# A change to a kernel

A Trainium2 kernel in raw Bass. Each change is traced through the code before it is run; then its result is given, and at the end why.

## The inputs

From the reference program:

~~~python
kernel_name = 'mk_perceiver_d1_seqx_r2_40a6de'
~~~

The reference program's inputs, by name, type and shape:

~~~text
x: float32 [4, 128, 512]
ctx_1024: float32 [4, 2048, 512]
L0_xattn_Wq: float32 [512, 512]
L0_xattn_bq: float32 [512]
L0_xattn_Wk: float32 [512, 512]
L0_xattn_bk: float32 [512]
L0_xattn_Wv: float32 [512, 512]
L0_xattn_bv: float32 [512]
L0_xattn_Wo: float32 [512, 512]
L0_xattn_bo: float32 [512]
L0_attn_Wq: float32 [512, 512]
L0_attn_Wk: float32 [512, 512]
L0_attn_Wv: float32 [512, 512]
L0_attn_Eq: float32 [129, 32]
L0_attn_Ek: float32 [129, 32]
L0_attn_Ev: float32 [129, 32]
L0_ffn_Wq: float32 [512, 512]
L0_ffn_bq: float32 [512]
L0_ffn_Wk: float32 [512, 512]
L0_ffn_bk: float32 [512]
L0_ffn_Wv: float32 [512, 512]
L0_ffn_bv: float32 [512]
L0_ffn_Wp: float32 [512, 512]
L0_ffn_bp: float32 [512]
L0_ffn_Wr: float32 [15, 512]
L0_ffn_br: float32 [15]
L0_ffn_Ws: float32 [2, 512]
L0_ffn_bs: float32 [2]
L0_ffn_temperature: float32 [16, 1, 1]
L0_ffn_query_embedding: float32 [16, 1, 32]
~~~

## The kernel

This version passes the check below. Parts that the changes do not touch are left out, as marked.

~~~python
from contextlib import ExitStack
import concourse.bass as bass
import numpy as np
from concourse import mybir
F32 = mybir.dt.float32
F32R = mybir.dt.float32r
ACT = mybir.ActivationFunctionType
ALU = mybir.AluOpType
AX = mybir.AxisListType
P = 128
B = 4
D = 512
C = D // P
H = 16
HD = D // H
J = P // HD
G = B * C
SK = 2048
T = SK // P
NR = 15
NG = NR + 2
# ... lines 22 to 31 left out
SCALE = float(HD) ** -0.5
def program(nc, a, out):
    with ExitStack() as ctx:
        def sb(name, shape, dt=F32):
            return ctx.enter_context(nc.sbuf_tensor(name, shape, dt))
        def sem(name):
            return ctx.enter_context(nc.semaphore(name))
        x_res = sb("x_res", [P, B, D])
        with ExitStack() as first:
            q_t = first.enter_context(nc.sbuf_tensor("q_t", [P, C, D], F32))
            late = first.enter_context(nc.sbuf_tensor("late", [P, 2, D], F32))
            acc = first.enter_context(nc.sbuf_tensor("acc", [P, 2, D], F32))
            odd_hi = first.enter_context(nc.sbuf_tensor("odd_hi", [P, C, D], F32R))
            odd_lo = first.enter_context(nc.sbuf_tensor("odd_lo", [P, C, D], F32R))
        blocks = sb("blocks", [P, G, J, P])
        with ExitStack() as head:
            head.enter_context(nc.sbuf_tensor("head_raw", [P, B * H, P], F32))
            wq_hi = head.enter_context(nc.sbuf_tensor("wq_hi", [P, C, D], F32R))
            wq_lo = head.enter_context(nc.sbuf_tensor("wq_lo", [P, C, D], F32R))
            xq_hi = head.enter_context(nc.sbuf_tensor("xq_hi", [P, C, D], F32R))
            xq_lo = head.enter_context(nc.sbuf_tensor("xq_lo", [P, C, D], F32R))
        s_buf = sb("s_buf", [P, 2, B * H, P])
        raw = sb("raw", [P, C, D])
        x_hi = sb("x_hi", [P, C, D], F32R)
        x_lo = sb("x_lo", [P, C, D], F32R)
        w_hi = sb("w_hi", [P, 2, C, D], F32R)
        w_lo = sb("w_lo", [P, 2, C, D], F32R)
        k_t = sb("k_t", [P, C, D])
        v_buf = sb("v_buf", [P, 2, B, D])
        extra = sb("extra", [P, 4096])
        bv_all = extra[:, 512:1024]
        bo_all = extra[:, 1024:1536]
        raw_odd = extra[:, 2048:4096].rearrange("p (c n) -> p c n", c=C)
        ev_rel = extra[:, :].rearrange("p (l d) -> p l d", d=HD)
        bias3 = extra[:, 0:3 * D].rearrange("p (n e) -> p n e", n=3)
        ident = sb("ident", [P, P])
        m_all = sb("m_all", [P, P])
        r_all = sb("r_all", [P, P])
        tab = sb("tab", [P, 3, 2 * P])
        cols = sb("cols", [P, 4, C])
        q_add = sb("q_add", [P, C])
        stats = sb("stats", [P, B, 6])
        mean_var = sb("mean_var", [P, B, 2])
        rstd = sb("rstd", [P, B])
        temp = sb("temp", [P, H + C])
        soft = sb("soft", [P, 3, H + C])
# ... lines 78 to 84 stand in the diff
        eps = gtmp[:, 0, 7:8]
        top8 = sb("top8", [P, B, 8])
        ps = ctx.enter_context(nc.psum_tensor("ps", [P, 8, 512], F32))
        def half(n, lo, hi):
            return s_buf[:, n, lo:hi, :].rearrange("p (c a) q -> p c (a q)", a=4)
        pieces = s_buf[:, :, :, :].rearrange("p n (e a) q -> p n e (a q)", e=8)
        ctx_parts = ((x_hi, x_lo), (odd_hi, odd_lo))
        def v_of(t):
            return v_buf[:, t % 2]
        projections = []
        for n in range(C * T + 3):
            if n < C * T:
                projections.append(("K",) + divmod(n, C))
            if n >= 3:
                projections.append(("V",) + divmod(n - 3, B))
        def k_step(t, i):
            return projections.index(("K", t, i))
        def v_step(t, b):
            return projections.index(("V", t, b))
        POOL_PIECES = 6
        def raw_of(t):
            return raw_odd if t % 2 else raw[:]
        def weight_raw(n):
            return raw_odd if n == 1 else raw[:]
        def k_bank(t, i):
            return 6 if t == 0 and i % 2 else 4
        def v_bank(t, b):
            if (t, b) == (0, 0) or (t == T - 1 and b in (1, 3)):
                return 4
            return 6 if t == 0 or (t, b) == (1, 0) else 0
        OUT_BANKS = (4, 5, 0, 1)
        THIRD_BANKS = (7, 4, 5, 6)
        LN_BANKS = (2, 3, 6, 7)
        def av_bank(t, w):
# ... lines 119 to 131 left out
        q_lb = k_t[:, :, :].rearrange("p h (l b) -> p h l b", b=B)
        def q_rows(hg):
            spare, at = (extra, B * ROWS) if hg < 2 else (flat, 6 * B * ROWS)
            return spare[:, at + hg % 2 * D:at + hg % 2 * D + D]
        def k_rows(hg):
            return v_buf[:, 1, hg, :]
        def by_row(t):
            return t.rearrange("p l b -> p b l")
        scratch = nc.dram_tensor("rel_scratch", (2, C, LG * GROUP), F32, kind="Internal").ap()
        ring = blocks[:, :].rearrange("p g j q -> p (g j q)")
        flat = s_buf[:, :, :, :].rearrange("p n h q -> p (n h q)")
        def staged(n):
            base = (n + 2) % SLOTS * 2 * ROWS
            return ring[:, base:base + 2 * ROWS].rearrange("p (g j w) -> p g j w", g=2, j=J)
        def slot_landed(engine, *slots):
            for slot in slots:
                n = (slot - 2) % SLOTS
                engine.wait_ge(s[f"rel_out_{n}"], 16 * len(range(n, NROUND, SLOTS)))
        def rows_of(t):
            return t.rearrange("p (b r) -> p b r", b=B)
        def rk_part(u):
            return rows_of(flat[:, u * B * ROWS:(u + 1) * B * ROWS])
        def rq_part(u):
            slot = u % 3
            if slot == 2:
                return rows_of(extra[:, 0:B * ROWS])
            return rows_of(flat[:, (C + slot) * B * ROWS:(C + slot + 1) * B * ROWS])
        def heads(t):
            return t.rearrange("p b (j w) -> p b j w", j=J)[:, :, :, 0:P]
        lg_all = flat[:, 0:G * ROWS].rearrange("p (u b j w) -> p u b j w", u=C, b=B, j=J)[:, :, :, :, 0:P]
        def lg(u):
            return flat[:, u * B * ROWS:(u + 1) * B * ROWS].rearrange("p (n w) -> p n w", w=WIN)[:, :, 0:P]
        ev_rows = v_buf[:, 1]
        def per_head(t, b):
            return t[:, :].rearrange("p (c b j o) -> p b c j o", c=C, b=B, o=1)[:, b].broadcast_to([P, C, J, HD])
        def by_head(t):
            return t.rearrange("p (c j d) -> p c j d", c=C, j=J)
# ... lines 169 to 175 stand in the diff
        def probs_t(u):
            return blocks[:, u * B:(u + 1) * B]
        names = """x_in_0 x_in_1 x_in_2 x_in_3 wq_in wk_in wv_in cols_in bv_in bo_in tab_in ctx_in_0 ctx_in_1 ctx_hi ctx_lo wq_split xq_split wkv_hi wkv_lo wraw_in wodd_in wsplit_hi wsplit_lo wo_lo wq2_lo
            tab_mul ones_done pos_psum pos_done x_hi_done x_lo_done small_in
            ident_done stats_done mv_done eps_done std_done rstd_done ln_done tr_done q_psum qadd_done qblk_done xb_done
            kv_psum kv_evac v_ready s_psum s_evac max_done m_steps m_done sub_dve sub_pool exp_done
            sum_done z_steps r_done attn_dve attn_pool av_first av_done late_evac acc_done
            wo_psum x1_done
            zero_done ev_in kf_evac kr_evac qr_evac q2_psum q2_evac k2_psum v2_psum v2_evac rel_psum rq_evac rk_evac
            rel_out_0 rel_out_1 rel_out_2 rel_out_3 rel_out_4 rel_out_5
            rq_in_0 rq_in_1 rq_in_2 rq_in_3 rk_in_0 rk_in_1 rk_in_2 rk_in_3
            lg_psum lg_done max2 sub2 exp2 sum2 rinv2
            at_psum at_done v2_dve av2 av2_evac av2_t av2_mul av2_done ev2 ev_t ev_mul x2_psum x2_done
            soft_dve soft_act
# ... lines 190 to 196 stand in the diff
                   ("Wq3", "q2_psum", C), ("Wk3", "v2_psum", B), ("Wv3", "q3_psum", B), ("Wp3", "k3_psum", C)]
        @block.sync
        def _(sp):
            def load(dst, src, name):
                sp.dma_start(dst, src).then_inc(s[name], 16)
            for b in range(B):
                load(x_res[:, b, :], a["x"][b], f"x_in_{b}")
            load(wq_raw, a["Wq1"], "wq_in")
            load(cols[:], a["cols"], "cols_in")
            load(wk_raw, a["Wk1"], "wk_in")
            load(raw[:], a["ctxT"][0], "ctx_in_0")
            load(tab[:, :, 0:2 * P - 1], a["RelTab"], "tab_in")
            load(wv_raw, a["Wv1"], "wv_in")
            load(bv_all, a["bv1"].partition_broadcast(P), "bv_in")
            load(bo_all, a["bo1"].partition_broadcast(P), "bo_in")
            def ctx_load(t):
                if t >= 2:
                    sp.wait_ge(s["ctx_hi"], C * (t - 1))
                    sp.wait_ge(s["ctx_lo"], C * (t - 1))
                load(raw_of(t), a["ctxT"][t], f"ctx_in_{t % 2}")
            ctx_load(1)
            load(temp[:, 0:H], a["temp"].partition_broadcast(P), "small_in")
            load(temp[:, H:H + C], a["temp_rows"], "small_in")
            load(w_gate[:], a["Wg"], "small_in")
            load(b_gate[:], a["bg"].partition_broadcast(P), "small_in")
            for t in range(2, T):
                ctx_load(t)
            def weight_load(n):
                if n < 2:
                    sp.wait_ge(s["ctx_hi"], C * (T - 1 + n))
                    sp.wait_ge(s["ctx_lo"], C * (T - 1 + n))
                else:
                    sp.wait_ge(s["wo_lo" if n == 2 else "wsplit_lo"], C if n == 2 else n - 1)
# ... lines 230 to 265 left out
            load(bias3, a["bias3"].rearrange("(o n) e -> o n e", o=1).broadcast_to([P, 3, D]), "b3_in")
            weight_load(6)
            weight_load(7)
            for b in range(B):
                sp.wait_ge(s["fin_done"], b + 1)
                sp.dma_start(out[b], x_res[:, b, :]).then_inc(s["out_done"], 16)
            sp.wait_ge(s["out_done"], 16 * B)
        @block.tensor
        def _(pe):
            mm = nc.tensor.matmul
            PARTS = ((0, 0), (0, 1), (1, 0))
            x_parts, w_parts = (x_hi, x_lo), (w_hi, w_lo)
            def transposes(y, k, b):
                pe.wait_ge(s["ln_done"], B * k + b + 1)
                for c in range(C):
                    last = nc.tensor.transpose(ps[:, ln_bank(k, b), c * P:(c + 1) * P], y[:, b, c * P:(c + 1) * P], ident[:])
                last.then_inc(s["tr_done"], 1)
            def proj_t(slot, bank, done, hg, low_ready=None, x_parts=x_parts):
                for n, (u, v) in enumerate(PARTS):
                    if n == 2 and low_ready is not None:
                        pe.wait_ge(s[low_ready[0]], low_ready[1])
                    for c in range(C):
                        last = mm(ps[:, bank, :], w_parts[v][:, slot, c, hg * P:(hg + 1) * P], x_parts[u][:, c, :],
                                  start=n + c == 0, stop=n == 2 and c == C - 1)
                last.then_inc(done, 1)
            def proj_half(slot, bank, done, hg, k):
                terms = [(u, v, c) for u, v in PARTS for c in range(C)]
                for u, v, c in terms[6 * k:6 * k + 6]:
                    last = mm(ps[:, bank, :], w_parts[v][:, slot, c, hg * P:(hg + 1) * P], x_parts[u][:, c, :],
                              start=(u, v, c) == terms[0], stop=(u, v, c) == terms[-1], skip_group_check=True)
                if k == 1:
                    last.then_inc(done, 1)
            def proj_n(slot, bank, done, b, x_parts=x_parts, low_ready=None):
                for n, (u, v) in enumerate(PARTS):
                    if n == 2 and low_ready is not None:
                        pe.wait_ge(s[low_ready[0]], low_ready[1])
                    for c in range(C):
                        last = mm(ps[:, bank, :], x_parts[u][:, c, b * P:(b + 1) * P], w_parts[v][:, slot, c, :],
                                  start=n + c == 0, stop=n == 2 and c == C - 1)
                last.then_inc(done, 1)
            def residual_in(b):
# ... lines 307 to 311 left out
                mm(ps[:, OUT_BANKS[b], :], ident[:], x_res[:, b, :], start=True, stop=False, skip_group_check=True)
            def out_term(b, c, u, v, last):
                return mm(ps[:, OUT_BANKS[b], :], ctx_parts[1][u][:, c, b * P:(b + 1) * P], w_parts[v][:, 0, c, :],
                          start=False, stop=last, skip_group_check=True)
# ... lines 316 to 332 left out
            def out_proj(slot, bank, done, b, x_parts=x_parts, low_ready=None):
                for n, (u, v) in enumerate(PARTS):
                    if n == 2 and low_ready is not None:
                        pe.wait_ge(s[low_ready], b + 1)
                    for c in range(C):
                        last = mm(ps[:, bank, :], x_parts[u][:, b, c * P:(c + 1) * P], w_parts[v][:, slot, c, :],
# ... lines 339 to 368 left out
            def score(t, w):
# ... lines 370 to 377 left out
                for b in range(B):
                    for j in range(J):
                        rows, keys = slice(j * HD, (j + 1) * HD), slice(b * P, (b + 1) * P)
                        pair = ps[:, j, :].rearrange("p (i q v) -> p i q v", i=2, v=2)[:, b // 2, :, b % 2]
                        last = mm(pair, k_t[rows, w, keys], q_t[rows, w, keys], start=True, stop=True, skip_group_check=True)
                last.then_inc(s["s_psum"], 1)
            def attend(t, w):
# ... lines 385 to 403 left out
                for b in range(B):
                    for j in range(J):
                        h = w * J + j
                        last = mm(ps[j * HD:(j + 1) * HD, bank, b * P:(b + 1) * P], v_of(t)[:, b, h * HD:(h + 1) * HD],
                                  probs[:, j, b // 2, :, b % 2], start=b == 0 and (opens or t == 0),
                                  stop=opens or t == T - 1, skip_group_check=True)
# ... lines 410 to 412 left out
            def keep_warm(bank, n):
                for _ in range(n):
                    mm(ps[:, bank, 0:P], ident[:], ident[:], start=True, stop=True, skip_group_check=True)
# ... lines 416 to 422 left out
            for w_part in (wq_hi, wq_lo):
                if w_part is wq_lo:
                    pe.wait_ge(s["wq_split"], 3)
                for hg in range(C):
                    for c in range(C):
                        mm(ps[:, hg, :], w_part[:, c, hg * P:(hg + 1) * P], xq_hi[:, c, :],
                           start=w_part is wq_hi and c == 0, stop=False, skip_group_check=True)
            pe.wait_ge(s["xq_split"], B)
            for hg in range(C):
                for c in range(C):
                    last = mm(ps[:, hg, :], wq_hi[:, c, hg * P:(hg + 1) * P], xq_lo[:, c, :],
                              start=False, stop=c == C - 1, skip_group_check=True)
# ... lines 435 to 437 left out
            mm(ps[:, 5, 0:2 * P - 1], r_all[0:HD, :], pos_w[0:HD, 0:2 * P - 1], start=True,
               stop=True).then_inc(s["pos_psum"], 1)
            def gather(w):
# ... lines 441 to 443 left out
                mm(ps[:, w, :], ident[:], acc[:, w - 2, :], start=True, stop=False, skip_group_check=True)
# ... lines 445 to 500 left out
            def relative(n):
# ... lines 502 to 511 left out
                for g in (2 * part, 2 * part + 1):
                    for j in range(J):
                        rows = slice(j * HD, (j + 1) * HD)
                        group = rows_lb[rows, hg, g * LB:(g + 1) * LB, :].rearrange("p l b -> p (l b)")
                        window = P - LB * (g + 1)
                        last = mm(ps[:, j, g % 2 * WIN:(g % 2 + 1) * WIN], group, tab[rows, table, window:window + WIN],
                                  start=True, stop=True, skip_group_check=True)
# ... lines 519 to 527 left out
            def logits(u):
# ... lines 529 to 533 left out
                for j in (0, 2, 3, 1):
                    if u == 0 and j == 1:
                        pe.wait_ge(s["qr_evac"], C)
                    for b in range(B):
                        mm(ps[:, 4 + j, b * P:(b + 1) * P], heads(rq_part(u))[:, b, j, :], ident[:],
                           start=b == 0, stop=False, is_transpose=True, skip_group_check=True)
                for b in range(B):
                    for j in range(J):
                        rows = slice(j * HD, (j + 1) * HD)
                        last = mm(ps[:, 4 + j, b * P:(b + 1) * P], q_rows(u)[rows, b * P:(b + 1) * P],
                                  k_rows(u)[rows, b * P:(b + 1) * P], start=False, stop=True, skip_group_check=True)
                last.then_inc(s["lg_psum"], 1)
            def attention_t(u, batches=range(B)):
# ... lines 547 to 555 left out
                for b in batches:
# ... lines 557 to 562 left out
                    for j in range(J):
                        last = nc.tensor.transpose(ps[:, base + b, j * P:(j + 1) * P], lg_all[:, u, b, j, :], ident[:])
# ... lines 565 to 590 left out
            def attend2(hg):
                for b in range(B):
                    if hg == C - 1:
                        pe.wait_ge(s["at_done"], 3 * B + b + 1)
                    for j in range(J):
                        part = slice((hg * J + j) * HD, (hg * J + j + 1) * HD)
                        last = mm(ps[j * HD:(j + 1) * HD, b, hg * P:(hg + 1) * P], v_buf[:, 1, b, part],
                                  probs_t(hg)[:, b, j, :], start=hg == 0, stop=hg == C - 1, skip_group_check=True)
# ... lines 599 to 608 left out
            def attended_t(b):
                pe.wait_ge(s["av2_evac"], b + 1)
                for hg in range(C):
                    last = mm(ps[:, b, hg * P:(hg + 1) * P], k_t[:, b, hg * P:(hg + 1) * P], ident[:],
                              start=hg == 0, stop=False, is_transpose=True, skip_group_check=True)
                last.then_inc(s["av2_t"], 1)
            pe.wait_ge(s["ev_in"], 16)
            for bank in range(4):
# ... lines 617 to 619 left out
                for n in range(8):
                    for i in range(4):
                        l = i * HD + bank * 8 + n
                        last = mm(ps[i * HD:(i + 1) * HD, 4 + bank, n * 64:(n + 1) * 64], ev_rel[:, l, :],
                                  blocks[:, :, :, l].rearrange("p (u b) j -> p b u j", u=C), start=n == 0, stop=n == 7,
                                  skip_group_check=True)
                last.then_inc(s["ev2"], 1)
            def queries3(b):
                if b == 0:
                    weight_ready(4)
                for n, (u, v) in enumerate(PARTS):
# ... lines 631 to 636 left out
                            transposes(y_ln, 2, b + 1)
                        pe.wait_ge(s["x_lo_done"], 2 * C + b + 1)
                    for c in range(C):
                        last = mm(ps[:, THIRD_BANKS[b], :], x_parts[u][:, c, b * P:(b + 1) * P], w_parts[v][:, 0, c, :],
                                  start=n + c == 0, stop=n == 2 and c == C - 1, skip_group_check=True)
                last.then_inc(s["q3_psum"], 1)
            def table_values(b):
                pe.wait_ge(s["av2_done"], b + 1)
                pe.wait_ge(s["ev_mul"], b + 1)
                mm(ps[:, b, :], ident[:], ev_rows[:, b, :], start=False, stop=True,
                   skip_group_check=True).then_inc(s["x2_psum"], 1)
            def add_zeros(n):
                for _ in range(n):
                    mm(ps[:, B - 1, 0:P], m_all[:], ident[:], start=False, stop=False, skip_group_check=True)
            pe.wait_ge(s["zero_done"], 1)
            pe.wait_ge(s["av2_done"], B)
            add_zeros(12)
            table_values(0)
            add_zeros(5)
            table_values(1)
            table_values(2)
            pe.wait_ge(s["ev_t"], B)
            transposes(y_ln, 2, 0)
            table_values(B - 1)
            for b in range(B):
                queries3(b)
            def keys3(hg):
                if hg == 0:
                    weight_ready(5)
                pe.wait_ge(s["q3_bias"], hg + 1)
                proj_t(1, THIRD_BANKS[hg], s["k3_psum"], hg)
            def values3(b):
                if b == 0:
                    weight_ready(6)
# ... lines 671 to 681 stand in the diff
                    pe.wait_ge(s["q3t_dve"], 2)
                else:
                    pe.wait_ge(s["sub3"], u)
                pe.wait_ge(s["k3_evac"], u + 1)
                for b in range(B):
                    for j in range(J):
                        rows = slice(j * HD, (j + 1) * HD)
                        cols_b = slice(b * P, (b + 1) * P)
                        last = mm(ps[:, j, cols_b], q3_t[rows, u, cols_b], k_t[rows, u, cols_b], start=True, stop=True,
                                  skip_group_check=True)
                last.then_inc(s["lg3_psum"], 1)
            def attention3_t(u, batches=range(B)):
                pe.wait_ge(s["exp3"], u + 1)
                for b in batches:
                    if u == 0:
                        pe.wait_ge(s["v3_done"], b + 1)
                    else:
                        pe.wait_ge(s["at3_done"], B * (u - 1) + b + 1)
                    for j in range(J):
                        last = nc.tensor.transpose(ps[:, THIRD_BANKS[b], j * P:(j + 1) * P], lg3(u)[:, b * J + j, :], ident[:])
                    last.then_inc(s["at3_psum"], 1)
            def values3_sum(u):
                if u == 0:
                    pe.wait_ge(s["v3_done"], B)
                    pe.wait_ge(s["sub3"], C)
                pe.wait_ge(s["at3_done"], B * (u + 1))
                for b in range(B):
                    for j in range(J):
                        h = u * J + j
                        last = mm(ps[j * HD:(j + 1) * HD, b, u * P:(u + 1) * P], v_buf[:, 1, b, h * HD:(h + 1) * HD],
# ... lines 712 to 723 stand in the diff
                pe.wait_ge(s["ot3_hi"], b + 1)
                out_proj(1, b, s["y_psum"], b, low_ready="ot3_lo")
            keys3(0)
            keys3(1)
            queries3_t()
            keys3(2)
            logits3(0)
            keys3(3)
            values3(0)
            logits3(1)
            values3(1)
            values3(2)
            logits3(2)
            values3(3)
            attention3_t(0, range(B - 1))
            logits3(3)
            attention3_t(0, range(B - 1, B))
            attention3_t(1)
            attention3_t(2)
            values3_sum(0)
            values3_sum(1)
            attention3_t(3)
            values3_sum(2)
            values3_sum(3)
            for b in range(B):
                pe.wait_ge(s["r3_done"], b + 2)
                for hg in range(C):
                    last = nc.tensor.transpose(ps[:, THIRD_BANKS[b], hg * P:(hg + 1) * P], v_buf[:, 0, b, hg * P:(hg + 1) * P],
# ... lines 752 to 763 stand in the diff
        def _(act):
            copy = nc.scalar.copy
            def ln_std(k, b):
                act.wait_ge(s["mv_done"], B * k + b + 1)
                nc.scalar.activation(rstd[:, b:b + 1], mean_var[:, b, 1:2], ACT.Sqrt, bias=eps).then_inc(s["std_done"], 1)
            def weight_hi(n):
                if n == 1:
                    act.wait_ge(s["wodd_in"], 16)
                else:
                    act.wait_ge(s["wraw_in"], 16 * max(n, 1))
                act.wait_ge(s[WEIGHTS[n][1]], WEIGHTS[n][2])
                copy(w_hi[:, n % 2], weight_raw(n)).then_inc(s["wsplit_hi"], 1)
            def ctx_split(t, b):
                if b == 0:
                    act.wait_ge(s[f"ctx_in_{t % 2}"], 16 * (t // 2) + 16)
                if t >= 2:
                    act.wait_ge(s["kv_psum"], v_step(t - 2, b) + 1)
                rows = slice(b * P, (b + 1) * P)
                copy(ctx_parts[t % 2][0][:, :, rows], raw_of(t)[:, :, rows]).then_inc(s["ctx_hi"], 1)
            def k_copy(t, i):
                act.wait_ge(s["kv_psum"], k_step(t, i) + 1)
                if t > 0:
                    act.wait_ge(s["s_psum"], C * (t - 1) + i + 1)
                nc.scalar.activation(k_t[:, i, :], ps[:, k_bank(t, i), :], ACT.Identity,
                                     bias=cols[:, 1, i:i + 1]).then_inc(s["kv_evac"], 1)
            def v_copy(t, b):
                act.wait_ge(s["kv_psum"], v_step(t, b) + 1)
                if t >= 2 and b == 0:
                    act.wait_ge(s["av_first"], t - 1)
                elif t >= 2:
                    act.wait_ge(s["av_done"], C * (t - 1))
                copy(v_of(t)[:, b, :], ps[:, v_bank(t, b), :]).then_inc(s["kv_evac"], 1)
            def s_copy(t, w):
# ... lines 797 to 927 left out
            def exp2(u):
# ... lines 929 to 932 left out
                for b in range(B):
                    if b % 2 == 0:
                        act.wait_ge(s["sub2"], C + b // 2)
                    for n in range(b * J, b * J + J):
                        last = nc.scalar.activation(lg(u)[:, n, :], lg(u)[:, n, :], ACT.Exp, scale=SCALE,
                                                    bias=rmax[:, u * H + n:u * H + n + 1])
# ... lines 939 to 967 left out
            for b in range(B):
                act.wait_ge(s["av2"], b + 1)
                copy(k_t[:, b, :], ps[:, b, :]).then_inc(s["av2_evac"], 1)
# ... lines 971 to 983 left out
            def keys3(hg):
                act.wait_ge(s["k3_psum"], hg + 1)
                nc.scalar.activation(k_t[:, hg, :], ps[:, THIRD_BANKS[hg], :], ACT.Identity,
                                     bias=cols[:, 2, hg:hg + 1]).then_inc(s["k3_evac"], 1)
            def queries3_t(hg):
                act.wait_ge(s["q3t_psum"], hg + 1)
                nc.scalar.activation(q3_t[:, hg, :], ps[:, hg, :], ACT.Identity,
                                     bias=cols[:, 3, hg:hg + 1]).then_inc(s["q3t_act"], 1)
            def exp3(u):
# ... lines 993 to 996 left out
                for n in range(H):
                    last = nc.scalar.activation(lg3(u)[:, n, :], lg3(u)[:, n, :], ACT.Exp, scale=SCALE,
                                                accum_out=rsum[:, u * H + n:u * H + n + 1])
                last.then_inc(s["exp3"], 1)
            def at3_copy(u):
                for b in range(B):
                    act.wait_ge(s["at3_psum"], B * u + b + 1)
                    copy(probs_t(u)[:, b], ps[:, THIRD_BANKS[b], :].rearrange("p (j q) -> p j q", j=J)).then_inc(s["at3_done"], 1)
# ... lines 1005 to 1025 left out
            for b in range(B):
                act.wait_ge(s["av3"], b + 1)
                copy(k_t[:, b, :], ps[:, b, :]).then_inc(s["ot3_evac"], 1)
            for b in range(B):
                act.wait_ge(s["ot3_done"], b + 1)
                copy(x_hi[:, b, :], k_t[:, b, :]).then_inc(s["ot3_hi"], 1)
            act.wait_ge(s["g_sub"], 2)
            nc.scalar.activation(gate[:], gate[:], ACT.Exp).then_inc(s["g_exp"], 1)
        @block.gpsimd
        def _(pool):
            pool.memset(ident[:], 0.0).then_inc(s["ident_done"], 1)
            pool.wait_ge(s["ident_done"], 1)
            pool.affine_select(out=ident[:], in_=ident[:], compare_op=ALU.not_equal, fill=1.0, base=0,
# ... lines 1039 to 1042 left out
            def v_bias(t, b):
                pool.wait_ge(s["kv_evac"], v_step(t, b) + 1)
                v = v_of(t)[:, b, :]
                pool.tensor_tensor(v, v, bv_all, ALU.add).then_inc(s["v_ready"], 1)
# ... lines 1047 to 1059 left out
            def spread(t, n):
                return t[:, :].rearrange("p (o q u) -> p o q u", o=1, u=1).broadcast_to([P, n, P, 2])
# ... lines 1062 to 1067 left out
            def normalise(t):
                pool.wait_ge(s["r_done"], 2 * t + 1)
                for p in range(8 - POOL_PIECES if t < T - 1 else 5, 8):
                    part = pairs(t, p, 1)
                    pool.tensor_tensor(part, part, spread(r_all, 4), ALU.mult).then_inc(s["attn_pool"], 1)
            def late_add(t, w):
# ... lines 1074 to 1076 left out
                pool.tensor_tensor(acc[:, w - 2, :], acc[:, w - 2, :], late[:, w - 2, :], ALU.add).then_inc(s["acc_done"], 1)
# ... lines 1078 to 1081 left out
            bo = bo_all.rearrange("p (o e) -> p o e", o=1).broadcast_to([P, B, D])
            pool.tensor_tensor(x_res[:], x_res[:], bo, ALU.add).then_inc(s["xb_done"], 1)
# ... lines 1084 to 1123 left out
            bp = bias3[:, 2:3, :].broadcast_to([P, B, D])
            pool.tensor_tensor(x_res[:], x_res[:], bp, ALU.add).then_inc(s["xp_done"], 1)
# ... lines 1126 to 1129 left out
        def _(dve):
            tt = nc.vector.tensor_tensor
# ... lines 1132 to 1142 left out
            def split_lo(k, b):
                dve.wait_ge(s["x_hi_done"], B * (k + 1) + b + 1)
                cols_b = slice(b * P, (b + 1) * P)
                tt(x_lo[:, :, cols_b], ps[:, ln_bank(k, b), :].rearrange("p (c q) -> p c q", c=C), x_hi[:, :, cols_b],
# ... lines 1147 to 1160 left out
            tt(wq_lo[:], wq_raw, wq_hi[:], ALU.subtract).then_inc(s["wq_split"], 1)
            for b in range(B):
                dve.wait_ge(s["x_hi_done"], b + 1)
                cols_b = slice(b * P, (b + 1) * P)
                tt(xq_lo[:, :, cols_b], ps[:, ln_bank(0, b), :].rearrange("p (c q) -> p c q", c=C), xq_hi[:, :, cols_b],
                   ALU.subtract).then_inc(s["xq_split"], 1)
            nc.vector.memset(r_all[:], 1.0).then_inc(s["ones_done"], 1)
            dve.wait_ge(s["tab_in"], 16)
            tt(pos_w[0:HD, 0:2 * P - 1], tab[0:HD, 1, 0:2 * P - 1], tab[0:HD, 2, 0:2 * P - 1],
# ... lines 1170 to 1173 left out
            tt(w_lo[:, 0], wk_raw, w_hi[:, 0], ALU.subtract).then_inc(s["wkv_lo"], 1)
            for b in range(B):
                dve.wait_ge(s["ctx_hi"], b + 1)
                rows = slice(b * P, (b + 1) * P)
                tt(x_lo[:, :, rows], raw[:, :, rows], x_hi[:, :, rows], ALU.subtract).then_inc(s["ctx_lo"], 1)
            dve.wait_ge(s["wkv_hi"], 2)
            tt(w_lo[:, 1], wv_raw, w_hi[:, 1], ALU.subtract).then_inc(s["wkv_lo"], 1)
# ... lines 1181 to 1199 left out
            def early_maximum(t, k):
# ... lines 1201 to 1203 left out
                tt(m_ps, m_ps, m_next[:, k % 2, :], ALU.max).then_inc(s["m_steps"], 1)
            def late_maximum(t):
# ... lines 1206 to 1209 left out
                tt(m_all[:], m_ps, m_next[:, 1, :], ALU.max).then_inc(s["m_done"], 1)
                tt(m_ps, m_ps, m_next[:, 1, :], ALU.max).then_inc(s["m_done"], 1)
            def subtract(t):
                dve.wait_ge(s["m_done"], 2 * t + 2)
                for u in range(3):
                    part = pairs(t, 2 * u, 2)
                    tt(part, part, m_wide.broadcast_to([P, 8, P, 2]), ALU.subtract).then_inc(s["sub_dve"], 1)
            def total(t, k):
# ... lines 1218 to 1221 left out
                nc.vector.tensor_reduce(r_ps if k == 0 else z_next[:, k % 2, :], over_pairs(t, p, n), AX.XY,
                                        ALU.add).then_inc(s["sum_done"], 1)
            def inverse(t):
                dve.wait_ge(s["sum_done"], 3 * t + 2)
                tt(r_ps, r_ps, z_next[:, 1, :], ALU.add).then_inc(s["z_steps"], 1)
# ... lines 1227 to 1229 left out
                tt(r_ps, r_ps, z_next[:, 0, :], ALU.add).then_inc(s["z_steps"], 1)
# ... lines 1231 to 1233 left out
                nc.vector.reciprocal(r_all[:], r_ps).then_inc(s["r_done"], 1)
                dve.wait_ge(s["r_done"], 2 * t + 1)
                nc.vector.tensor_copy(r_ps, r_all[:]).then_inc(s["r_done"], 1)
            def normalise(t):
                dve.wait_ge(s["r_done"], 2 * t + 2)
                for p, n in ((0, 2),) if t < T - 1 else ((0, 2), (2, 2), (4, 1)):
                    part = pairs(t, p, n)
                    tt(part, part, r_wide.broadcast_to([P, 4 * n, P, 2]), ALU.mult).then_inc(s["attn_dve"], 1)
# ... lines 1242 to 1263 left out
            for c in range(C):
                dve.wait_ge(s["x_hi_done"], C + c + 1)
                tt(odd_lo[:, c, :], ps[:, av_bank(T - 1, c), :], odd_hi[:, c, :], ALU.subtract).then_inc(s["x_lo_done"], 1)
# ... lines 1267 to 1275 left out
            tt(w_lo[:, 0, 2:4], raw[:, 2:4], w_hi[:, 0, 2:4], ALU.subtract).then_inc(s["wq2_lo"], 1)
            dve.wait_ge(s["soft_act"], 2)
            nc.vector.scalar_tensor_tensor(soft[:, 0], temp[:], 0.0, soft[:, 2], ALU.max, ALU.add).then_inc(s["soft_dve"], 1)
            dve.wait_ge(s["soft_dve"], 2)
            tt(cols[:, 3, :], cols[:, 3, :], soft[:, 0, H:H + C], ALU.mult).then_inc(s["qe_done"], 1)
            def relative(n):
# ... lines 1282 to 1284 left out
                for g in range(2):
                    window = P - LB * (n % 2 * 2 + g + 1)
                    p_w = pos_w[:, window:window + WIN].rearrange("p (o w) -> p o w", o=1).broadcast_to([P, J, WIN])
                    done = tt(staged(n)[:, g], ps[:, 0:J, g * WIN:(g + 1) * WIN], p_w, ALU.add)
                done.then_inc(s["rq_evac"], 1)
            def keys(t, b):
                return t[:, b * H:(b + 1) * H].rearrange("p (h o) -> p h o", o=1).broadcast_to([P, H, P])
            def add2(u):
# ... lines 1293 to 1295 left out
                tt(part, ps[:, 4:8, :].rearrange("p j (b m) -> p b j m", b=B), part, ALU.add).then_inc(s["lg_done"], 1)
            def softmax2(u):
                dve.wait_ge(s["lg_done"], u + 1)
                nc.vector.tensor_reduce(rmax[:, u * H:(u + 1) * H], lg(u), AX.X, ALU.max).then_inc(s["max2"], 1)
                dve.wait_ge(s["max2"], u + 1)
                tt(lg(u), lg(u), keys(rmax, u), ALU.subtract).then_inc(s["sub2"], 1)
            def softmax2_last(n):
                u = C - 1
                part = heads(rk_part(u))[:, 2 * n:2 * n + 2]
                tt(part, ps[:, 4:8, :].rearrange("p j (b m) -> p b j m", b=B)[:, 2 * n:2 * n + 2], part,
                   ALU.add).then_inc(s["lg_done"], 1)
                dve.wait_ge(s["lg_done"], C + n)
                top = rmax[:, u * H + 8 * n:u * H + 8 * n + 8]
# ... lines 1309 to 1311 left out
            def total2(u):
                dve.wait_ge(s["exp2"], u + 1 if u < C - 1 else C - 1 + B)
                nc.vector.tensor_reduce(rsum[:, u * H:(u + 1) * H], lg(u), AX.X, ALU.add).then_inc(s["sum2"], 1)
# ... lines 1315 to 1344 left out
            for b in range(B):
                dve.wait_ge(s["av2_t"], b + 1)
                tt(by_head(ps[:, b, :]), by_head(ps[:, b, :]), per_head(rinv, b), ALU.mult).then_inc(s["av2_mul"], 1)
                dve.wait_ge(s["av2_mul"], b + 1)
                tt(ps[:, b, :], ps[:, b, :], x_res[:, b, :], ALU.add).then_inc(s["av2_done"], 1)
            def ev_transpose(b):
                if b == 0:
                    dve.wait_ge(s["ev2"], 4)
                cols_ev = ps[:, 4:8, :].rearrange("p a n -> p (a n)").rearrange("p (l n) -> p n l", l=HD)
                nc.vector.transpose(ev_rows[:, b, :].rearrange("p (n d) -> p n d", d=HD),
                                    cols_ev[:, b * H:(b + 1) * H, :]).then_inc(s["ev_t"], 1)
# ... lines 1356 to 1360 left out
            tt(by_head(ev_rows[:, 0, :]), by_head(ev_rows[:, 0, :]), per_head(rinv, 0), ALU.mult).then_inc(s["ev_mul"], 1)
# ... lines 1362 to 1371 left out
            def bias_q3(b):
                dve.wait_ge(s["q3_psum"], b + 1)
                tt(q3[:, b, :], ps[:, THIRD_BANKS[b], :], bias3[:, 0, :], ALU.add).then_inc(s["q3_bias"], 1)
            def squares3(b):
                dve.wait_ge(s["q3_sq"], b + 1)
                nc.vector.tensor_reduce(rsum[:, b * H:(b + 1) * H], sq3[:, b, :].rearrange("p (h d) -> p h d", d=HD), AX.X,
                                        ALU.add).then_inc(s["q3_ss"], 1)
            def bias_v3(b):
                dve.wait_ge(s["v3_psum"], b + 1)
                tt(v_buf[:, 1, b, :], ps[:, THIRD_BANKS[b], :], bias3[:, 1, :], ALU.add).then_inc(s["v3_done"], 1)
            def softmax3(u):
                dve.wait_ge(s["lg3_psum"], u + 1)
                part = ps[:, 0:J, :].rearrange("p j (b m) -> p b j m", b=B)
                top = rmax[:, u * H:(u + 1) * H]
                nc.vector.tensor_reduce(top.rearrange("p (b j) -> p b j", b=B), part, AX.X, ALU.max).then_inc(s["max3"], 1)
                dve.wait_ge(s["max3"], u + 1)
                wide = top.rearrange("p (b j o) -> p b j o", b=B, o=1).broadcast_to([P, B, J, P])
                tt(lg3(u).rearrange("p (b j) m -> p b j m", b=B), part, wide, ALU.subtract).then_inc(s["sub3"], 1)
            def total3(u):
                dve.wait_ge(s["exp3"], u + 1)
                nc.vector.tensor_reduce(rsum[:, u * H:(u + 1) * H], lg3(u), AX.X, ALU.add).then_inc(s["sum3"], 1)
            def scaled3(b):
                dve.wait_ge(s["ot3_evac"], b + 1)
                dve.wait_ge(s["rb_psum"], b + 1)
                tt(k_t[:, b, :], k_t[:, b, :], ps[:, THIRD_BANKS[b], :], ALU.mult).then_inc(s["ot3_done"], 1)
            def scaled3_lo(b):
                dve.wait_ge(s["ot3_hi"], b + 1)
                tt(x_lo[:, b, :], k_t[:, b, :], x_hi[:, b, :], ALU.subtract).then_inc(s["ot3_lo"], 1)
# ... lines 1400 to 1411 left out
            tt(r3.rearrange("p (b h) -> p b h", b=B), rinv[:, :].rearrange("p (b h) -> p b h", b=B),
               soft[:, 0:1, 0:H].broadcast_to([P, B, H]), ALU.mult).then_inc(s["q3_rsp"], 1)
            dve.wait_ge(s["q3_rsp"], 2)
            for b in range(B):
                dst = q3[:, b, :].rearrange("p (h d) -> p h d", d=HD)
                tt(dst, dst, r3[:, b * H:(b + 1) * H].rearrange("p (h o) -> p h o", o=1).broadcast_to([P, H, HD]),
                   ALU.mult).then_inc(s["q3_done"], 1)
            dve.wait_ge(s["qe_done"], 1)
            for hg in (2, 3):
                dve.wait_ge(s["q3t_psum"], hg + 1)
                nc.vector.tensor_scalar(q3_t[:, hg, :], ps[:, hg, :], cols[:, 3, hg:hg + 1], None,
                                        ALU.add).then_inc(s["q3t_dve"], 1)
            softmax3(0)
            bias_v3(0)
            softmax3(1)
            bias_v3(1)
            bias_v3(2)
            softmax3(2)
            bias_v3(3)
            softmax3(3)
            for u in range(SUMS, C):
                total3(u)
            dve.wait_ge(s["sum3"], C - SUMS)
            dve.wait_ge(s["exp3"], C)
            nc.vector.reciprocal(rinv[:], rsum[:]).then_inc(s["r3_done"], 1)
            dve.wait_ge(s["r3_done"], 1)
            for b in range(B):
                nc.vector.tensor_copy(by_head(v_buf[:, 0, b, :]), per_head(rinv, b)).then_inc(s["r3_done"], 1)
            scaled3(0)
            scaled3(1)
            scaled3_lo(0)
            scaled3(2)
            scaled3_lo(1)
# ... lines 1445 to 1458 stand in the diff
            for b in range(B):
                nc.vector.max(top8[:, b, :], gate[:, b, 0:NR]).then_inc(s["g_top"], 1)
            nc.vector.tensor_reduce(gtmp[:, :, 2], routed, AX.X, ALU.add).then_inc(s["g_steps"], 1)
            nc.vector.tensor_reduce(gtmp[:, :, 3], shared, AX.X, ALU.add).then_inc(s["g_steps"], 1)
            dve.wait_ge(s["g_top"], B)
            nc.vector.tensor_reduce(gtmp[:, :, 4], top8[:, :, 0:3], AX.X, ALU.add).then_inc(s["g_steps"], 1)
            dve.wait_ge(s["g_steps"], 3)
            nc.vector.reciprocal(gtmp[:, :, 2:4], gtmp[:, :, 2:4]).then_inc(s["g_steps"], 1)
            dve.wait_ge(s["g_steps"], 4)
            tt(shared, shared, gtmp[:, :, 3:4].broadcast_to([P, B, 2]), ALU.mult).then_inc(s["g_steps"], 1)
            nc.vector.scalar_tensor_tensor(gtmp[:, :, 4], gtmp[:, :, 4], 3.0, gtmp[:, :, 2], ALU.mult,
                                           ALU.mult).then_inc(s["g_steps"], 1)
            dve.wait_ge(s["g_steps"], 6)
            tt(gtmp[:, :, 5], gate[:, :, NR], gate[:, :, NR + 1], ALU.add).then_inc(s["g_steps"], 1)
            nc.vector.scalar_tensor_tensor(gtmp[:, :, 6], gate[:, :, NR + 1], 2.0, gtmp[:, :, 4], ALU.mult,
                                           ALU.mult).then_inc(s["g_steps"], 1)
            dve.wait_ge(s["g_steps"], 8)
            nc.vector.scalar_tensor_tensor(gtmp[:, :, 7], gate[:, :, NR], 2.0, gtmp[:, :, 5], ALU.mult,
                                           ALU.mult).then_inc(s["g_steps"], 1)
            dve.wait_ge(s["g_steps"], 9)
            tt(rstd[:], gtmp[:, :, 6], gtmp[:, :, 7], ALU.add).then_inc(s["g_steps"], 1)
            dve.wait_ge(s["g_steps"], 10)
            dve.wait_ge(s["xp_done"], 1)
            for b in range(B):
                dve.wait_ge(s["y_psum"], b + 1)
                nc.vector.scalar_tensor_tensor(x_res[:, b, :], ps[:, b, :], rstd[:, b:b + 1], x_res[:, b, :],
                                               ALU.mult, ALU.add).then_inc(s["fin_done"], 1)
def kernel(**inputs):
    import concourse.bacc as bacc
    from concourse.bass_utils import run_bass_kernel_spmd
    f = {k: np.asarray(v) for k, v in inputs.items()}
    def chunks(w):
        return w.reshape(C, P, -1).transpose(1, 0, 2)
    rel = np.clip(np.arange(P)[:, None] - np.arange(P)[None, :], -64, 64) + 64
    span = np.arange(2 * P - 1)
    arrays = {
        "x": f["x"],
        "ctxT": f["ctx_1024"].reshape(B, T, P, C, P).transpose(1, 4, 3, 0, 2).reshape(T, P, C, D),
        "Wq1": chunks(f["L0_xattn_Wq"]), "Wk1": chunks(f["L0_xattn_Wk"]), "Wv1": chunks(f["L0_xattn_Wv"]),
        "Wo1": chunks(f["L0_xattn_Wo"]), "bv1": f["L0_xattn_bv"], "bo1": f["L0_xattn_bo"],
        "cols": np.stack([f["L0_xattn_bq"], f["L0_xattn_bk"], f["L0_ffn_bk"],
                          f["L0_ffn_query_embedding"].reshape(D)]).reshape(4, C, P).transpose(2, 0, 1),
        "Wq2": chunks(f["L0_attn_Wq"]), "Wk2": chunks(f["L0_attn_Wk"]), "Wv2": chunks(f["L0_attn_Wv"]),
        "EvRel": f["L0_attn_Ev"][rel.T],
        "RelTab": np.tile(np.stack([f["L0_attn_Ek"][np.clip(127 - span, -64, 64) + 64].T,
                                    f["L0_attn_Eq"][np.clip(span - 127, -64, 64) + 64].T,
# ... lines 1505 to 1511 stand in the diff
        "bias3": np.stack([f["L0_ffn_bq"], f["L0_ffn_bv"], f["L0_ffn_bp"]]),
    }
    arrays = {k: np.ascontiguousarray(v) for k, v in arrays.items()}
    nc = bacc.Bacc("TRN2", target_bir_lowering=False, num_devices=1)
    aps = {k: nc.dram_tensor("in_" + k, v.shape, mybir.dt.from_np(v.dtype), kind="ExternalInput").ap()
           for k, v in arrays.items()}
    out = nc.dram_tensor("out", (B, P, D), F32, kind="ExternalOutput").ap()
    program(nc, aps, out)
    r = run_bass_kernel_spmd(nc, [{"in_" + k: v for k, v in arrays.items()}], core_ids=[0])
    return r.results[0]["out"]
~~~

## The check

Each version is built for the chip and then run in the instruction-level simulator with its race detector on. The run must end, and the outputs must be finite and agree with the reference within bounds. A version can fail by a data race, a semaphore race, a deadlock, NaN or inf, wrong values, a read of memory that it has not written, or a refusal by the build. The simulator fills memory that was never written with NaN and refuses most reads of bytes that still belong to an earlier tile.

## Change 1, to the kernel above

~~~diff
--- before.py
+++ after.py
@@ -78,7 +78,7 @@
         rmax = sb("rmax", [P, B * H])
         rsum = sb("rsum", [P, B * H])
         rinv = sb("rinv", [P, B * H])
-        w_gate = sb("w_gate", [P, C, NG])
+        w_gate = sb("w_gate", [P, C, HD])
         b_gate = sb("b_gate", [P, NG])
         gate = sb("gate", [P, B, NG])
         gtmp = sb("gtmp", [P, B, 8])
@@ -169,7 +169,7 @@
         q3 = s_buf[:, 1, 0:16, :].rearrange("p (b a) n -> p b (a n)", b=B)
         sq3 = s_buf[:, 1, 16:32, :].rearrange("p (b a) n -> p b (a n)", b=B)
         q3_t = s_buf[:, 1, 32:48, :].rearrange("p (c a) n -> p c (a n)", c=C)
-        r3 = ps[:, 3, 0:B * H]
+        r3 = ps[:, THIRD_BANKS[3], 0:B * H]
         SUMS = 2
         def lg3(u):
             return s_buf[:, 0, u * H:(u + 1) * H, :]
@@ -190,7 +190,7 @@
             b3_in xp_done
             q3_psum q3_bias q3_sq q3_ss q3_rt q3_rsp qe_done q3_done q3t_psum q3t_act q3t_dve k3_psum k3_evac v3_psum v3_done
             lg3_psum max3 sub3 exp3 sum3 r3_done rb_psum ot3_done at3_psum at3_done av3 ot3_evac ot3_hi ot3_lo
-            g_psum g_bias g_sub g_exp g_top g_steps y_psum fin_done out_done""".split()
+            g_psum g_rows g_bias g_sub g_exp g_top g_steps y_psum fin_done out_done""".split()
         s = {n: sem(n) for n in names}
         block = ctx.enter_context(nc.Block())
         WEIGHTS = [("Wo1", "kv_psum", k_step(T - 1, C - 1) + 1), ("Wk2", "kv_psum", 8 * T), ("Wq2", "wo_psum", B), ("Wv2", "k2_psum", C),
@@ -671,11 +671,12 @@
                 pe.wait_ge(s["k3_evac"], b + 1)
                 proj_n(0, THIRD_BANKS[b], s["v3_psum"], b)
             def queries3_t():
-                pe.wait_ge(s["q3_done"], B)
-                for hg in range(C):
-                    for b in range(B):
+                for b in range(B):
+                    pe.wait_ge(s["q3_done"], b + 1)
+                    for hg in range(C):
                         last = nc.tensor.transpose(ps[:, hg, b * P:(b + 1) * P], q3[:, b, hg * P:(hg + 1) * P], ident[:])
-                    last.then_inc(s["q3t_psum"], 1)
+                        if b == B - 1:
+                            last.then_inc(s["q3t_psum"], 1)
             def logits3(u):
                 if u == 0:
                     pe.wait_ge(s["q3t_act"], 2)
@@ -712,12 +713,16 @@
                                   probs_t(u)[:, b, j, :], start=u == 0, stop=u == C - 1, skip_group_check=True)
                     if u == C - 1:
                         last.then_inc(s["av3"], 1)
-            def gates(b):
-                pe.wait_ge(s["ot3_done"], b + 1)
+            def gates():
+                pe.wait_ge(s["ot3_done"], B)
                 for hg in range(C):
-                    last = mm(ps[:, THIRD_BANKS[b], 0:NG], k_t[:, b, hg * P:(hg + 1) * P], w_gate[:, hg, :],
-                              start=hg == 0, stop=hg == C - 1)
+                    for b in range(B):
+                        last = mm(ps[b * HD:(b + 1) * HD, THIRD_BANKS[0], 0:P], w_gate[:, hg, :],
+                                  k_t[:, b, hg * P:(hg + 1) * P], start=hg == 0, stop=hg == C - 1, skip_group_check=True)
                 last.then_inc(s["g_psum"], 1)
+            def gates_t():
+                pe.wait_ge(s["g_rows"], 1)
+                nc.tensor.transpose(ps[:, THIRD_BANKS[1], 0:P], r_all[:], ident[:]).then_inc(s["g_psum"], 1)
             def final(b):
                 if b == 0:
                     weight_ready(7)
@@ -752,12 +757,10 @@
                                                ident[:])
                 last.then_inc(s["rb_psum"], 1)
             pe.wait_ge(s["small_in"], 64)
-            gates(0)
-            gates(1)
             final(0)
-            gates(2)
+            gates()
             final(1)
-            gates(3)
+            gates_t()
             final(2)
             final(3)
         @block.scalar
@@ -1445,14 +1448,16 @@
             scaled3(3)
             scaled3_lo(2)
             scaled3_lo(3)
-            for b in range(B):
-                dve.wait_ge(s["g_psum"], b + 1)
-                tt(gate[:, b, :], ps[:, THIRD_BANKS[b], 0:NG], b_gate[:], ALU.add).then_inc(s["g_bias"], 1)
-            dve.wait_ge(s["g_bias"], B)
+            dve.wait_ge(s["g_psum"], 1)
+            nc.vector.tensor_copy(r_all[:], ps[:, THIRD_BANKS[0], 0:P]).then_inc(s["g_rows"], 1)
+            dve.wait_ge(s["g_psum"], 2)
+            tt(gate[:], ps[:, THIRD_BANKS[1], 0:P].rearrange("p (b g) -> p b g", b=B)[:, :, 0:NG],
+               b_gate[:, :].rearrange("p (o g) -> p o g", o=1).broadcast_to([P, B, NG]), ALU.add).then_inc(s["g_bias"], 1)
+            dve.wait_ge(s["g_bias"], 1)
             routed, shared = gate[:, :, 0:NR], gate[:, :, NR:NG]
             nc.vector.tensor_reduce(gtmp[:, :, 0], routed, AX.X, ALU.max).then_inc(s["g_bias"], 1)
             nc.vector.tensor_reduce(gtmp[:, :, 1], shared, AX.X, ALU.max).then_inc(s["g_bias"], 1)
-            dve.wait_ge(s["g_bias"], B + 2)
+            dve.wait_ge(s["g_bias"], 3)
             tt(routed, routed, gtmp[:, :, 0:1].broadcast_to([P, B, NR]), ALU.subtract).then_inc(s["g_sub"], 1)
             tt(shared, shared, gtmp[:, :, 1:2].broadcast_to([P, B, 2]), ALU.subtract).then_inc(s["g_sub"], 1)
             dve.wait_ge(s["g_exp"], 1)
@@ -1505,7 +1510,7 @@
                                     f["L0_attn_Ek"][np.clip(span - 127, -64, 64) + 64].T], axis=1), (J, 1, 1)),
         "Wq3": chunks(f["L0_ffn_Wq"].T), "Wk3": chunks(f["L0_ffn_Wk"].T), "Wv3": chunks(f["L0_ffn_Wv"].T),
         "Wp3": chunks(f["L0_ffn_Wp"].T),
-        "Wg": chunks(np.concatenate([f["L0_ffn_Wr"], f["L0_ffn_Ws"]]).T),
+        "Wg": chunks(np.concatenate([f["L0_ffn_Wr"], f["L0_ffn_Ws"], np.zeros((HD - NG, D), np.float32)]).T),
         "bg": np.concatenate([f["L0_ffn_br"], f["L0_ffn_bs"]]),
         "temp": f["L0_ffn_temperature"].reshape(H),
         "temp_rows": np.repeat(f["L0_ffn_temperature"].reshape(C, J), HD, axis=1).T,
~~~

### Trace

1. The hunks in order.
- `w_gate` goes from [P, C, 17] to [P, C, 32].
- `r3` moves from PSUM bank 3 to `THIRD_BANKS[3]`, which is bank 6.
- The semaphore `g_rows` is added.
- `queries3_t` on PE puts batch outside and waits `q3_done` b+1. `q3t_psum` is raised only in the b = 3 trip.
- `gates` becomes one call with output in bank 7, gates on partitions. `gates_t` transposes `r_all` into bank 4.
- The PE tail order is `final(0)`, `gates()`, `final(1)`, `gates_t()`, `final(2)`, `final(3)`.
- DVE copies bank 7 to `r_all`, then does one bias add from bank 4. The `g_bias` counts become 1 and 3.
- `Wg` gets 15 zero rows.

2. Does `w_gate` still fit? Bytes per partition: `x_res` 8192. The `first` tensors and `blocks` take 32768 each, and the former are released before the latter. The `head` tensors and `s_buf` take 65536 each, likewise. `raw` through `extra` is 98304. The sum is 204800. `ident`, `m_all`, `r_all` and `tab` add 4608, giving 209408. The small tensors `cols` to `top8` add 64+16+96+32+16+80+240+768+512+68+272+128+128 = 2420, giving 211828. The Trainium skill gives about 208 KiB usable, 212992. About 1 KiB remains, and 32-byte rounding costs only some 108 bytes. It fits.

3. Does the load match? Wr gives 15 rows, Ws 2 and the zeros HD − NG = 15, so 32 rows by 512. After `.T` and `chunks` the shape is [128, 4, 32], the tile's shape. All 32 columns are written by the DMA, and PE waits `small_in` 64 (four loads of 16) before the tail.

4. `r3` in bank 6. `THIRD_BANKS = (7, 4, 5, 6)` is defined above the use. Who else holds bank 6 between the `r3` write and its last read?
- `queries3(3)` writes it, and `bias_q3(3)` reads it. `r3` comes from `rinv` over all heads, behind sums of squares that need every `q3_bias`, so both have ended.
- `keys3(3)` writes bank 6 next, and waits only `q3_bias` 4, which does not cover the `r3` reads. On the PE queue, however, it stands after `queries3_t()`, whose last trip waits `q3_done` 4. All four reads of `r3` are then complete.
- Meanwhile `keys3(0)` and `keys3(1)` use banks 7 and 4, ACT evacuates those same banks, and `queries3_t` uses 0 to 3. None is bank 6.
The multiply has one PSUM input, `r3`, beside `q3` in SBUF, which is legal.

5. `queries3_t`, first trip b = 0: wait `q3_done` 1, then transposes write columns 0:128 of banks 0 to 3 while DVE may be scaling `q3[:, 1]`. DVE's PSUM reads are in bank 6 now, so the old bank 3 clash does not arise. The SBUF rows read and written differ by batch. Middle trip b = 2: wait 3, columns 256:384. Last trip b = 3: wait 4, and after bank hg is finished `q3t_psum` becomes hg+1.
Could an earlier reader of banks 0 to 3 now be uncovered? Between `q3_done` 1 and 4 DVE executes no wait, so the earlier signal carries the same cross-engine ordering as the later one, apart from DVE's own `r3` reads, handled above.

6. Are the consumers right? ACT or DVE waits `q3t_psum` hg+1 and reads bank hg. Matmuls complete in program order by the Trainium skill, so all four column blocks of that bank have landed when hg's b = 3 transpose signals, and PE has moved to bank hg+1. Each transpose is its own overwrite, so clearing written bits costs no accumulated data.

7. `gates()` arithmetic. lhsT is `w_gate[:, hg, :]` [128, 32], rhs is `k_t[:, b, hg*P:(hg+1)*P]` [128, 128]. The output is [32, 128] at partitions 32b of bank 7, matching the slice. The old form used `k_t` as lhsT, so rows of `k_t` are features and columns are queries; the new result is its transpose. Both operands are fp32.

8. Does interleaving four open groups in bank 7 destroy sums? At hg = 0 each b has `start`. The Trainium skill says a first matmul clears the bank only on the 32-partition quadrants that it writes. Batch b owns quadrant b: 0:32, 32:64, 64:96, 96:128. hg = 1, 2 add and hg = 3 stops. Column tiles may share a bank, and all four use the full K = 128 rows, so there are no different row tiles.

9. Bank 7 ownership: `scaled3(0)` was the last reader of the inverse rows there, and `ot3_done` 4 covers it, along with bank 4's reader `scaled3(1)`. `ot3_done` 4 also covers every in-place write of `k_t` that `gates` reads. ACT's `x_hi` copies only read `k_t`.

10. `tensor_copy(r_all[:], ps[:, 7, 0:P])` waits `g_psum` 1. All 128 partitions and 128 columns were written, padding rows as zeros, so nothing unwritten is read. `r_all`'s printed earlier uses are the ones, the table product and the first attention's normalising, whose consumers lie far up the PE chain. Some lines are left out; those naming it that are shown have no late reader.

11. `gates_t` waits `g_rows` 1, so PE reads finished data. Entry r_all[32b+g, q] goes to ps[q, 4, 32b+g]. DVE waits `g_psum` 2, views "p (b g)" with b = 4, g = 32, and takes 0:17: [128, 4, 17], equal to `gate[:]` and to the broadcast `b_gate`. One input is PSUM. `b_gate`'s load is covered through PE's `small_in` wait and `g_psum`.

12. Does the new handshake close a cycle? PE `final(0)` needs `ot3_hi` 1 and `ot3_lo` 1; `gates` needs `ot3_done` 4; `final(1)` needs `ot3_hi` 2 and `ot3_lo` 2. DVE issues all `scaled3` and `scaled3_lo` calls before its `g_psum` wait, and ACT's `ot3_hi` copies need only `ot3_done`. Then `gates` → copy → `final(1)` → `gates_t` → bias. `weight_ready(7)` is partly unseen, but no DVE split stands in the printed tail behind `g_psum`. No cycle appears.

13. `final(0)` lost the preceding `ot3_done` 2. It writes bank 0, and `ot3_hi` 1 follows ACT's evacuation of that bank on the same queue, with the matching `x_hi` data complete. `final` writes banks 0 to 3 while DVE works in 7 or 4, so no collision arises.

14. Counts: `g_bias` 1 after the add, then two maxima make 3, matching the wait. `g_sub` still reaches 2 for ACT's exponent. The printed names total 156 with `g_rows`, below the 256 on the core, of which some are reserved.

15. No fault was found. The riskiest new access is `r3` in bank 6 against `keys3(3)`; `pe.wait_ge(s["q3_done"], b + 1)` at b = 3, ahead of it on the same queue, closes it. Next is the four-group accumulation in bank 7, closed by the quadrant split. The forecast is a pass, with residual doubt over left-out uses of `r_all`.

Verdict before the run: it passes the check (chance of passing: 90 in 100).

### Result

The version passed the check. It also gave the right result on a Trainium2 chip.

## Why change 1 passed

A near version failed with a data race:

~~~text
PsumBankConflict: PSUM bank conflict (core 0): PE WRITE(ps) and the earlier DVE READ(ps) both use PSUM bank 3, partitions 0-31, and nothing orders them: the earlier instruction is DVE instruction #458 and engine PE is only synchronized with DVE instructions through #455.
Prior Instruction I-8769 : DVE TensorTensor out=[dt.float32@s_buf_set+9728:[[16384, 128], [1, 512]]] in=[dt.float32@s_buf_set+9728:[[16384, 128], [1, 512]], dt.float32@ps_set+1584:[[4096, 128], [1, 16], [0, 32]]] op=AluOpType.mult  update:S[q3_done]++1
[cut]
~~~

From that version to this one:

~~~diff
--- before.py
+++ after.py
@@ -170,5 +170,5 @@
         sq3 = s_buf[:, 1, 16:32, :].rearrange("p (b a) n -> p b (a n)", b=B)
         q3_t = s_buf[:, 1, 32:48, :].rearrange("p (c a) n -> p c (a n)", c=C)
-        r3 = ps[:, 3, 0:B * H]
+        r3 = ps[:, THIRD_BANKS[3], 0:B * H]
         SUMS = 2
         def lg3(u):
~~~

The riskiest spot is `queries3_t`, which now starts after `pe.wait_ge(s["q3_done"], b + 1)` with b = 0. DVE may still be running the other three `q3` multiplies, each reading `r3` from PSUM, while PE transposes into banks 0 to 3. What keeps this safe is `r3 = ps[:, THIRD_BANKS[3], 0:B * H]`, which is bank 6.

The near version kept `ps[:, 3, 0:B * H]`. Its message names DVE #458 reading `ps_set+1584`. 1584 = 3·512 + 48, so this is bank 3, the b = 3 slice of `r3`. The `s_buf_set+9728` operand is 8192 + 3·512, which is `q3[:, 3]`. PE was synchronised only through #455, three multiplies earlier, which fits a wait for `q3_done` 1. The PE writer is cut; it is likely the hg = 3 transpose of b = 0.

The kernel before the change also had `r3` in bank 3, but `pe.wait_ge(s["q3_done"], B)` held PE behind all four reads.

The rule is in both the message and the Trainium skill's PSUM page: two engines on one bank and 32-partition quadrant must be ordered, whatever the columns. The skill page says that such a collision raises an error on the chip; that harm in the near version is not run.

Bank 6's next writer, `keys3(3)`, stands after `queries3_t()`, whose last trip waits for 4.

The trace in hindsight. Steps 4 and 5 decided it: they placed `r3` in bank 6, out of reach of the transposes, and ordered `keys3(3)` behind the last `q3_done` wait. The near run confirms that clash.

Step 13 is wrong in one detail. While `final` writes banks 0 to 3, DVE is not only in banks 7 or 4: `scaled3(2)` and `scaled3(3)` may still read banks 5 and 6 beside `final(0)`, and DVE's last multiplies read banks 0 to 3, each behind its `y_psum`. Its conclusion of no collision stands. The recounts hold: 211828 bytes with 108 of rounding against about 208 KiB, 156 semaphores, `g_bias` 1 then 3, and `g_psum` 1 then 2.

Step 4 leans on left-out lines for the sums of squares, step 10 for later uses of `r_all`, and step 12 for part of `weight_ready(7)`. The pass settles those doubts for the simulator, and the chip run gave the right result for the four-group accumulation of step 8.

To carry over. When a wait for all of another engine's steps becomes a wait per step, list the PSUM banks that the remaining steps still read and compare them with the banks now written early, by bank and quadrant and not by column.
